# A change to a kernel

A Trainium2 kernel in Tile for eight cores. Each change is traced through the code before it is run; then its result is given, and at the end why.

## The reference

~~~python
import numpy as np
import jax
import jax.numpy as jnp
def _softmax(x, axis=-1):
    return jax.nn.softmax(x, axis=axis)
def _gelu(x):
    return jax.nn.gelu(x, approximate=True)
def _silu(x):
    return jax.nn.silu(x)
def _sigmoid(x):
    return jax.nn.sigmoid(x)
def _layernorm(x, axis=-1, eps=1e-5):
    m = jnp.mean(x, axis=axis, keepdims=True)
    v = jnp.var(x, axis=axis, keepdims=True)
    return (x - m) / jnp.sqrt(v + eps)
def _scatter_add(tgt, idx, src, axis=0):
    return tgt.at[idx].add(src)
def _segment_sum(src, seg, n):
    return jax.ops.segment_sum(src, seg, n)
kernel_name = 'mk_adj_resnorm_d2_adj_64_36567a'
def setup_float32(seed: int = 0):
    np.random.seed(seed)
    _w = jnp.asarray
    def _rec_inputs():
        import jax
        import jax.numpy as jnp
        _gk = jax.random.key(0)
        x = -0.0002928 + 1 * jax.random.normal(jax.random.fold_in(_gk, 1), (8, 2048, 64), jnp.float32)
        _w = (1.0 + jnp.arange(2048, dtype=jnp.float32)) ** -0.5
        _w = _w / _w.mean()
        _pij = jnp.clip(0.00390625 * _w[:, None] * _w[None, :], 0.0, 1.0)
        _a = jax.random.uniform(jax.random.fold_in(_gk, 2), (2048, 2048)) < _pij
        _a = jnp.logical_or(_a, jnp.swapaxes(_a, -1, -2))
        _a = jnp.logical_or(_a, jnp.eye(2048, dtype=bool))
        _af = _a.astype(jnp.float32)
        _af = _af / jnp.maximum(_af.sum(-1, keepdims=True), 1.0)
        adj = _af
        return x, adj
    x, adj = _rec_inputs()
    def _L0_gnn_setup():
        import jax, jax.numpy as jnp
        import numpy as np
        key = jax.random.key(0)
        ks = jax.random.split(key, 5)
        B, N, IN, OUT, K, D = (32, 2048, 64, 64, 3, 16)
        x = jax.random.normal(ks[0], (B, N, IN), dtype=jnp.float32)
        A = jax.random.uniform(ks[1], (N, N), dtype=jnp.float32)
        A = A / jnp.sum(A, axis=-1, keepdims=True)
        embedding = jax.random.normal(ks[2], (N, D), dtype=jnp.float32) * 0.3
        weight = jax.random.normal(ks[3], (D, K, IN, OUT), dtype=jnp.float32) * 0.1
        bias = jax.random.normal(ks[4], (D, OUT), dtype=jnp.float32) * 0.1
        return {'x': x, 'A': A, 'embedding': embedding, 'weight': weight, 'bias': bias}
    _L0_gnn_all = _L0_gnn_setup()
    _L0_gnn_in = {k: v for k, v in _L0_gnn_all.items() if k in ('embedding', 'weight', 'bias', )}
    del _L0_gnn_all
    def _L1_gnn_setup():
        import jax, jax.numpy as jnp
        import numpy as np
        CHEB_K = 3
        EMBED_DIM = 16
        DIM_IN = 64
        DIM_OUT = 64
        key = jax.random.key(0)
        k1, k2, k3, k4, k5 = jax.random.split(key, 5)
        B, N, C, D = (32, 2048, DIM_IN, EMBED_DIM)
        x = jax.random.normal(k1, (B, N, C), dtype=jnp.float32)
        node_embeddings = jax.random.normal(k2, (N, D), dtype=jnp.float32)
        lap = jax.random.normal(k3, (N, N), dtype=jnp.float32) / jnp.sqrt(jnp.float32(N))
        weights_pool = jax.random.normal(k4, (D, CHEB_K + 1, C, DIM_OUT), dtype=jnp.float32) * 0.05
        bias_pool = jax.random.normal(k5, (D, DIM_OUT), dtype=jnp.float32) * 0.05
        return {'x': x, 'node_embeddings': node_embeddings, 'lap': lap, 'weights_pool': weights_pool, 'bias_pool': bias_pool}
    _L1_gnn_all = _L1_gnn_setup()
    _L1_gnn_in = {k: v for k, v in _L1_gnn_all.items() if k in ('node_embeddings', 'weights_pool', 'bias_pool', )}
    del _L1_gnn_all
    return {
        "x": x,
        "adj": adj,
        "L0_gnn_embedding": _L0_gnn_in["embedding"],
        "L0_gnn_weight": _L0_gnn_in["weight"],
        "L0_gnn_bias": _L0_gnn_in["bias"],
        "L1_gnn_node_embeddings": _L1_gnn_in["node_embeddings"],
        "L1_gnn_weights_pool": _L1_gnn_in["weights_pool"],
        "L1_gnn_bias_pool": _L1_gnn_in["bias_pool"],
    }
def reference_float32(x, adj, L0_gnn_embedding, L0_gnn_weight, L0_gnn_bias, L1_gnn_node_embeddings, L1_gnn_weights_pool, L1_gnn_bias_pool):
    import jax
    import jax.numpy as jnp
    def _L0_gnn_ref(x, A, embedding, weight, bias):
        import jax, jax.numpy as jnp
        import numpy as np
        K = weight.shape[1]
        N = A.shape[-2]
        w = jnp.einsum('nd,dkio->nkio', embedding, weight)
        b = jnp.einsum('nd,do->no', embedding, bias)
        As = [jnp.eye(N, dtype=x.dtype)]
        if K > 1:
            As.append(A)
        for _ in range(2, K):
            As.append(2.0 * (A @ As[-1]) - As[-2])
        A_stack = jnp.stack(As, 0)
        x_g = jnp.einsum('knm,bmc->bnkc', A_stack, x)
        out = jnp.einsum('bnki,nkio->bno', x_g, w)
        return out + b
    def _L1_gnn_ref(x, node_embeddings, lap, weights_pool, bias_pool):
        import jax, jax.numpy as jnp
        import numpy as np
        CHEB_K = 3
        EMBED_DIM = 16
        DIM_IN = 64
        DIM_OUT = 64
        N = node_embeddings.shape[0]
        support_set = [jnp.eye(N, dtype=x.dtype), lap]
        for _ in range(2, CHEB_K):
            support_set.append(2.0 * lap @ support_set[-1] - support_set[-2])
        apt = jax.nn.softmax(jax.nn.relu(node_embeddings @ node_embeddings.T), axis=1)
        support_set.append(apt)
        supports = jnp.stack(support_set, axis=0)
        weights = jnp.einsum('nd,dkio->nkio', node_embeddings, weights_pool)
        bias = node_embeddings @ bias_pool
        x_g = jnp.einsum('knm,bmc->bknc', supports, x)
        x_g = jnp.transpose(x_g, (0, 2, 1, 3))
        out = jnp.einsum('bnki,nkio->bno', x_g, weights) + bias
        return out
    x = _layernorm(x + _L0_gnn_ref(x, adj, L0_gnn_embedding, L0_gnn_weight, L0_gnn_bias), axis=-1)
    x = _layernorm(x + _L1_gnn_ref(x, L1_gnn_node_embeddings, adj, L1_gnn_weights_pool, L1_gnn_bias_pool), axis=-1)
    return x
def setup_inputs():
    return {k: jnp.asarray(v).astype(jnp.bfloat16) for k, v in setup_float32(0).items()}
def reference(**inputs):
    out = reference_float32(**{k: v.astype(jnp.float32) for k, v in inputs.items()})
    return jax.tree.map(lambda v: v.astype(jnp.bfloat16), out)
~~~

## The kernel

This version passes the check below. Lines that stand in the diff are not repeated here, as marked.

~~~python
from concourse import mybir
import concourse.bass as bass
from concourse.masks import make_identity
BF = mybir.dt.bfloat16
F32 = mybir.dt.float32
ALU = mybir.AluOpType
AF = mybir.ActivationFunctionType
AX = mybir.AxisListType
GROUPS = [list(range(8))]
def input_shard_spec():
    return {}
class Kern:
    def __init__(self, tc, ins, outs, sb, ps):
        self.tc, self.nc, self.ins, self.out, self.sb, self.ps = tc, tc.nc, ins, outs[0], sb, ps
        self.flip = 0
    def evac(self, out, in_, scale=None, eng=None):
        nc = self.nc
        if eng is None:
            self.flip = (self.flip + 1) % 9
            eng = "s" if self.flip % 2 == 0 or self.flip == 1 else "v"
        if eng == "s":
            if scale is None:
                nc.scalar.copy(out, in_)
            else:
                nc.scalar.activation(out=out, in_=in_, func=AF.Copy, scale=scale)
        else:
            if scale is None:
                nc.vector.tensor_copy(out, in_)
            else:
                nc.vector.tensor_scalar(out=out, in0=in_, scalar1=scale, scalar2=None, op0=ALU.mult)
    def mm_bank(self):
# ... lines 32 to 102 stand in the diff
            nc.gpsimd.memset(self.cmat[64 * q : 64 * q + 64, 64 * q : 64 * q + 64], -1.0 / 64)
        nc.gpsimd.tensor_tensor(out=self.cmat[:], in0=self.cmat[:], in1=self.ident[:], op=ALU.add)
        self.eps = t([128, 1], "eps", F32)
        nc.vector.memset(self.eps[:], 1e-5)
        self.XA = [sb.tile([128, 128, 2, 8], BF, name="XA0", tag="XA"), None]
        self.XB = [sb.tile([128, 64, 2, 2, 8], BF, name="XB0", tag="XB"), None]
        nc.gpsimd.memset(self.XB[0][0:64, :, 1], 0.0)
        nc.gpsimd.memset(self.XB[0][64:128, :, 0], 0.0)
        self.WA = [sb.tile([128, 128, 2, 64], BF, name="WA0", tag="WA"), None]
        self.WB = [t([128, 64, 2, 64], "WB0"), t([128, 128, 2, 64], "WB1")]
        self.AT = t([128, 16, 2, 128], "AT")
# ... lines 114 to 126 stand in the diff
                p[:, 128 * q : 128 * q + 128], rep[:, q].rearrange("p g d -> p (g d)"), self.ident[:]
            )
        self.evac(self.eT[l][:].rearrange("p q j -> p (q j)"), p[:, 0:256], eng="s")
    def embed_B0(self):
        nc, sb = self.nc, self.sb
        rep = sb.tile([64, 2, 4, 2, 16], BF, name="erepB")
        for q in range(2):
            nc.vector.tensor_copy(
                rep[:, q], self.e_ownB[:, :, q].unsqueeze(1).to_broadcast([64, 4, 2, 16])
            )
        p = self.mm_bank_bf()
        for q in range(2):
            nc.tensor.transpose(
# ... lines 140 to 155 stand in the diff
        nc.vector.tensor_copy(rep[:], self.e_all[:].unsqueeze(2).to_broadcast([128, 16, 8, 16]))
        for half in range(2):
            p = self.mm_bank_bf()
            for i in range(8):
                nc.tensor.transpose(
                    p[:, 128 * i : 128 * i + 128],
# ... lines 162 to 171 stand in the diff
                nc.tensor.transpose(pv[:, tt, q], src(q, 4 * t4 + tt), self.ident[:])
        self.evac(dst[:, 4 * t4 : 4 * t4 + 4].rearrange("p t q j -> p (t q j)"), p[:], eng=eng)
    def softmax(self, q):
        nc, sb = self.nc, self.sb
        if q == 0:
            self.P = sb.tile([128, 2, 2048], BF, name="P", tag="P")
            self.mx = sb.tile([128, 2, 5], F32, name="mx")
            self.st = sb.tile([128, 2, 4], F32, name="smst")
            nc.vector.memset(self.mx[:, :, 4:5], 0.0)
        mx, st = self.mx, self.st
        banks = []
        for g in range(4):
            b = self.big_bank()
            nc.tensor.matmul(
                b[:],
                lhsT=self.eT[1][32 * g : 32 * g + 16, q, :],
                rhs=self.eT_all[32 * g : 32 * g + 16, 512 * g : 512 * g + 512],
                start=True, stop=True, tile_position=(32 * g, 0),
            )
            banks.append(b)
        for g in range(4):
            nc.vector.reduce_max(out=mx[:, q, g : g + 1], in_=banks[g][:], axis=AX.X)
        nc.vector.reduce_max(out=st[:, q, 0:1], in_=mx[:, q], axis=AX.X)
        nc.vector.tensor_scalar(
            out=st[:, q, 0:1], in0=st[:, q, 0:1], scalar1=-1.0, scalar2=None, op0=ALU.mult
        )
        nc.scalar.activation(out=st[:, q, 1:2], in_=st[:, q, 0:1], func=AF.Exp)
        for g in range(4):
            nc.scalar.activation(
                out=self.P[:, q, 512 * g : 512 * g + 512], in_=banks[g][:],
                func=AF.Exp, bias=st[:, q, 0:1],
            )
    def softmax_norm(self):
        nc, st = self.nc, self.st
        for q in range(2):
            nc.vector.tensor_scalar(
                out=self.P[:, q], in0=self.P[:, q], scalar1=st[:, q, 1:2], scalar2=None,
                op0=ALU.max, op1=ALU.add, accum_out=st[:, q, 2:3],
            )
            nc.vector.reciprocal(st[:, q, 3:4], st[:, q, 2:3])
# ... lines 212 to 235 stand in the diff
                lhsT=self.wrB[32 * g : 32 * g + 32, :, o + k],
                rhs=self.eTB[32 * g : 32 * g + 32].rearrange("p q a -> p (q a)"),
                start=True, stop=True, tile_position=(32 * g, 0),
            )
        return lambda: self.evac(
# ... lines 241 to 284 stand in the diff
                dst[r0 : r0 + 64, :, :, 2 * bc + b2].rearrange("c j q -> c q j"),
                pv[64 * b2 : 64 * b2 + 64], scale=scale, eng=eng,
            )
    def evac_T0(self, bc, pv, scale, eng):
        for jp in range(2):
            for b2 in range(2):
                self.evac(
                    self.XB[0][64 * jp : 64 * jp + 64, :, jp, :, 2 * bc + b2].rearrange("c a q -> c q a"),
# ... lines 293 to 299 stand in the diff
        w = 256 // pieces
        with tc.collective(replica_groups=GROUPS, shared_outs=[every[:]], sems=2) as cc:
# ... lines 302 to 352 stand in the diff
                nc.tensor.matmul(
                    b[:, 16 * j : 16 * j + 16],
                    lhsT=self.WA[l][:, J].rearrange("p q o -> p (q o)"),
# ... lines 356 to 362 stand in the diff
            n = 16 if l == 0 else 32
            w = 512 // n
            for j in range(n):
                J = n * k + j
                nc.tensor.matmul(
                    b[:, w * j : w * j + w],
                    lhsT=self.WB[l][:, J].rearrange("p q o -> p (q o)"),
                    rhs=self.XB[l][:, J].rearrange("p j q b -> p (j q b)" if l == 0 else "p q b -> p (q b)"),
                    start=False, stop=j == n - 1,
                )
            bv = b[:].rearrange("p (j q b) -> p q b j", q=2, b=8)
            for q in range(2):
                self.evac(yT[64 * q : 64 * q + 64, :, 32 * k : 32 * k + 32], bv[64 * q : 64 * q + 64, q], eng="vsvs"[k])
        res = sb.tile([128, 4, 2, 128], BF, name=f"xn{l}", tag="xn")
        every = sb.tile([128, 8, 4, 256], BF, name="xall", tag="xall")
        with self.tc.collective(replica_groups=GROUPS, shared_outs=[every[:]], sems=4) as cc:
            ps, ss = [], []
            for z in range(4):
                p = self.mm_bank()
                for b in range(2):
                    nc.tensor.matmul(
                        p[:, 128 * b : 128 * b + 128], lhsT=yT[:, 2 * z + b], rhs=self.cmat[:], start=True, stop=True
                    )
                sq = sb.tile([128, 4, 64], BF, name=f"sq{l}{z}", tag=f"sq{z}")
                s_ = sb.tile([128, 3, 4], F32, name=f"ss{l}{z}")
                nc.scalar.activation(out=sq[:], in_=p[:, 0:256].rearrange("p (a c) -> p a c", c=64), func=AF.Square)
                ps.append((p, sq))
                ss.append(s_)
            def stat(z):
                nc.vector.reduce_sum(out=ss[z][:, 0], in_=ps[z][1][:], axis=AX.X)
                nc.scalar.activation(
                    out=ss[z][:, 1], in_=ss[z][:, 0], func=AF.Sqrt, scale=1.0 / 64, bias=self.eps[:]
                )
            def norm(z):
                nc.vector.reciprocal(ss[z][:, 2], ss[z][:, 1])
                nc.vector.tensor_tensor(
                    out=res[:, z].rearrange("p q (b c) -> p b q c", b=2),
                    in0=ps[z][0][:, 0:256].rearrange("p (b q c) -> p b q c", b=2, q=2),
                    in1=ss[z][:, 2].rearrange("p (b q) -> p b q", b=2).unsqueeze(3).to_broadcast([128, 2, 2, 64]),
                    op=ALU.mult,
                )
                self.send(cc, every[:, :, z], res[:, z].rearrange("p q f -> p (q f)"), cc.sems[z])
            stat(0)
            for z in range(4):
                if z < 3:
                    stat(z + 1)
                norm(z)
        return res, every
    def run(self):
        nc, sb = self.nc, self.sb
        self.load()
        self.consts()
        E = mybir.EngineType
        with self.tc.manual_schedule(engines={E.PE, E.Activation, E.DVE, E.Pool, E.SP}):
            self.body()
    def body(self):
        nc, sb = self.nc, self.sb
# ... lines 420 to 482 stand in the diff
                nc.vector.tensor_copy(
                    o[:, 2 * z + b].rearrange("p (R q c) -> p R q c", q=2, c=64),
                    every[:, :, z].rearrange("p R (q b c) -> p R q b c", q=2, b=2)[:, :, :, b],
                )
            nc.sync.dma_start(
                out=self.out[2 * z : 2 * z + 2].rearrange("b (j t) c -> j b (t c)", t=16),
                in_=o[:, 2 * z : 2 * z + 2],
            )
    def eps_junk(self):
        return self.sb.tile([128, 1], F32, name="junk")[:]
def kernel(tc, ins, outs):
    with tc.sbuf_pool(name="sb", bufs=1) as sb, tc.psum_pool(name="ps", bufs=1) as ps:
        Kern(tc, ins, outs, sb, ps).run()
~~~

## The check

Each version is built for the chip and then run in the instruction-level simulator with its race detector on. The run must end, and the outputs must be finite and agree with the reference within bounds. A version can fail by a data race, a semaphore race, a deadlock, NaN or inf, wrong values, a read of memory that it has not written, or a refusal by the build. The simulator fills memory that was never written with NaN and refuses most reads of bytes that still belong to an earlier tile. Tile gives a tile its slot at its first write; tiles of one tag take their slots in the order in which the code first writes them, while other ready work may be reordered; a deadlock over slots is found when the kernel is built.

## Change 1, to the kernel above

~~~diff
--- before.py
+++ after.py
@@ -32,71 +32,81 @@
         return self.ps.tile([128, 512], F32, name="mmb", tag="mm", bufs=4)
     def mm_bank_bf(self):
         return self.ps.tile([128, 1024], BF, name="mmt", tag="mm", bufs=4)
+    def big_bank_bf(self):
+        return self.ps.tile([128, 1024], BF, name="bigt", tag="big", bufs=4)
     def big_bank(self):
         return self.ps.tile([128, 512], F32, name="bigb", tag="big", bufs=4)
     def load(self):
         nc, sb, ins = self.nc, self.sb, self.ins
-        pid = nc.sync.partition_id()
-        own = bass.ds(pid * 2, 2)
         t = lambda shape, name, dt=BF: sb.tile(shape, dt, name=name)
         self.e_all = t([128, 16, 16], "e_all")
         self.e_own = [t([128, 2, 16], "e_own0"), t([128, 2, 16], "e_own1")]
-        self.bias = [t([16, 64], "bias0"), t([16, 64], "bias1")]
+        self.bias = [t([16, 2, 64], "bias0"), t([16, 2, 64], "bias1")]
         self.a_sb = sb.tile([128, 2, 2048], BF, name="a_sb", tag="apt")
         self.x_all = sb.tile([128, 8192], BF, name="x_all", tag="xall")
-        self.xo = sb.tile([128, 8, 2, 64], BF, name="xo", tag="xo")
-        self.wr = t([128, 128, 64], "wr")
+        self.xo = sb.tile([128, 8, 2, 64], BF, name="xo")
+        self.wr = sb.tile([128, 128, 64], BF, name="wr", tag="wr")
         self.wrB = sb.tile([128, 128, 64], BF, name="wrB", tag="wrB")
+        self.e_ownB = t([64, 2, 2, 16], "e_ownB")
         e0, e1 = ins["L0_gnn_embedding"], ins["L1_gnn_node_embeddings"]
-        self.ident = sb.tile([128, 128], BF, name="ident")
-        make_identity(nc, self.ident[:])
-        nc.gpsimd.memset(self.wr[:, 64:128, :], 0.0)
-        nc.gpsimd.memset(self.wrB[:], 0.0)
         W0 = ins["L0_gnn_weight"].rearrange("d k i o -> d (k i) o")
-        W1 = ins["L1_gnn_weights_pool"].rearrange("d k i o -> d (k i) o")
+        self.W1 = ins["L1_gnn_weights_pool"].rearrange("d k i o -> d (k i) o")
         xv = self.x_all[:].rearrange("p (b f) -> p b f", b=8)
-        self.e_ownB = t([64, 2, 2, 16], "e_ownB")
         sync = nc.sync
+        def x_part(b0, b1, eng):
+            eng.dma_start(
+                out=xv[:, b0:b1], in_=ins["x"][b0:b1].rearrange("b (j t) c -> j b (t c)", t=16)
+            )
+        def w0a(g):
+            sync.dma_start(out=self.wr[32 * g : 32 * g + 16], in_=W0[:, 0:128, :])
         nc.scalar.dma_start(out=self.e_all[:], in_=e1.rearrange("(j t) d -> j t d", t=16))
+        x_part(0, 2, nc.scalar)
+        pid = nc.sync.partition_id()
+        own = bass.ds(pid * 2, 2)
         sync.dma_start(out=self.e_own[1][:], in_=e1.rearrange("(j t) d -> j t d", t=16)[:, own, :])
         A = ins["adj"].rearrange("(j t) m -> j t m", t=16)
         for q in range(2):
             sync.dma_start(out=self.a_sb[:, q : q + 1], in_=A[:, bass.ds(pid * 2 + q, 1), :])
-        def x_half(h):
-            sync.dma_start(
-                out=xv[:, 4 * h : 4 * h + 4],
-                in_=ins["x"][4 * h : 4 * h + 4].rearrange("b (j t) c -> j b (t c)", t=16),
-            )
-        x_half(0)
         sync.dma_start(out=self.e_own[0][:], in_=e0.rearrange("(j t) d -> j t d", t=16)[:, own, :])
-        for g in range(4):
-            sync.dma_start(out=self.wr[32 * g : 32 * g + 16], in_=W0[:, 0:128, :])
-            sync.dma_start(out=self.wr[32 * g + 16 : 32 * g + 32, 0:64], in_=W0[:, 128:192, :])
-        x_half(1)
+        x_part(2, 4, sync)
+        for g in range(2):
+            w0a(g)
+        x_part(4, 8, sync)
+        for g in range(2, 4):
+            w0a(g)
         for jp in range(2):
             sync.dma_start(
                 out=self.e_ownB[:, jp], in_=e0.rearrange("(a j t) d -> a j t d", j=2, t=16)[:, jp, own, :]
             )
-        for l, n in ((0, "L0_gnn_bias"), (1, "L1_gnn_bias_pool")):
-            sync.dma_start(out=self.bias[l][:], in_=ins[n][:, :])
         sync.dma_start(
             out=self.xo[:], in_=ins["x"].rearrange("b (j t) c -> j b t c", t=16)[:, :, own, :]
         )
+        for l, n in ((0, "L0_gnn_bias"), (1, "L1_gnn_bias_pool")):
+            for q in range(2):
+                sync.dma_start(out=self.bias[l][:, q], in_=ins[n][:, :])
         for g in range(4):
             for jp in range(2):
                 r = 32 * g + 16 * jp
                 sync.dma_start(out=self.wrB[r : r + 16, 64 * jp : 64 * jp + 64], in_=W0[:, 128:192, :])
-        self.W1 = W1
     def load_W1A(self):
+        self.wr1 = self.sb.tile([128, 128, 64], BF, name="wr1", tag="wr")
         for g in range(4):
-            self.nc.sync.dma_start(out=self.wr[32 * g : 32 * g + 16], in_=self.W1[:, 0:128, :])
-            self.nc.sync.dma_start(out=self.wr[32 * g + 16 : 32 * g + 32, 0:64], in_=self.W1[:, 128:192, :])
+            self.nc.sync.dma_start(out=self.wr1[32 * g : 32 * g + 16], in_=self.W1[:, 0:128, :])
     def load_W1B(self):
+        self.wrB1 = self.sb.tile([128, 128, 64], BF, name="wrB1", tag="wrB")
         for g in range(4):
-            self.nc.sync.dma_start(out=self.wrB[32 * g : 32 * g + 16], in_=self.W1[:, 128:256, :])
+            self.nc.sync.dma_start(out=self.wrB1[32 * g : 32 * g + 16], in_=self.W1[:, 128:256, :])
     def consts(self):
         nc, sb = self.nc, self.sb
         t = lambda shape, name, dt=BF: sb.tile(shape, dt, name=name)
+        self.ident = t([128, 128], "ident")
+        make_identity(nc, self.ident[:])
+        self.mhalf = t([128, 128], "mhalf")
+        nc.gpsimd.tensor_scalar(out=self.mhalf[:], in0=self.ident[:], scalar1=-0.5, scalar2=None, op0=ALU.mult)
+        self.dup = t([64, 2, 64], "dup")
+        nc.gpsimd.tensor_copy(self.dup[:], self.ident[0:64, 0:64].unsqueeze(1).to_broadcast([64, 2, 64]))
+        nc.gpsimd.memset(self.wrB[:], 0.0)
+        self.xq = [t([128, 4, 2, 128], "xq")]
         self.cmat = t([128, 128], "cmat")
         nc.gpsimd.memset(self.cmat[:], 0.0)
         for q in range(2):
@@ -114,13 +124,10 @@
         self.eT = [t([128, 2, 128], "eT0"), t([128, 2, 128], "eT1")]
         self.eTB = t([128, 2, 64], "eTB")
         self.eT_all = t([128, 2048], "eT_all")
-        self.bT = [t([128, 128], "bT0"), t([128, 128], "bT1")]
     def embed_own(self, l):
         nc, sb = self.nc, self.sb
-        rep = sb.tile([128, 2, 4, 32], BF, name=f"erep{l}")
-        src = self.e_own[l][:].unsqueeze(2).to_broadcast([128, 2, 4, 16])
-        nc.vector.tensor_copy(rep[:, :, :, 0:16], src)
-        nc.vector.tensor_scalar(out=rep[:, :, :, 16:32], in0=src, scalar1=-1.0, scalar2=None, op0=ALU.mult)
+        rep = sb.tile([128, 2, 8, 16], BF, name=f"erep{l}")
+        nc.vector.tensor_copy(rep[:], self.e_own[l][:].unsqueeze(2).to_broadcast([128, 2, 8, 16]))
         p = self.mm_bank_bf()
         for q in range(2):
             nc.tensor.transpose(
@@ -140,16 +147,6 @@
                 p[:, 64 * q : 64 * q + 64], rep[:, q].rearrange("a g j d -> a (g j d)"), self.ident[0:64, 0:64]
             )
         self.evac(self.eTB[:].rearrange("p q a -> p (q a)"), p[:, 0:128], eng="s")
-    def bias_T(self, l):
-        nc = self.nc
-        p = self.mm_bank()
-        for q in range(2):
-            nc.tensor.matmul(
-                p[64 * q : 64 * q + 64, 0:128],
-                lhsT=self.bias[l][:], rhs=self.eT[l][0:16, q, :],
-                start=True, stop=True, tile_position=(0, 64 * q),
-            )
-        self.evac(self.bT[l][:], p[:, 0:128], eng="v")
     def embed_all(self):
         nc, sb = self.nc, self.sb
         rep = sb.tile([128, 16, 8, 16], BF, name="erepall", tag="t1all")
@@ -162,10 +159,10 @@
                     rep[:, 8 * half + i].rearrange("p g d -> p (g d)"),
                     self.ident[:],
                 )
-            self.evac(self.eT_all[:, 1024 * half : 1024 * half + 1024], p[:], eng="vs"[half])
-    def transposed_slices(self, src, dst, t4, eng):
-        nc = self.nc
-        p = self.mm_bank_bf()
+            self.evac(self.eT_all[:, 1024 * half : 1024 * half + 1024], p[:], eng="v")
+    def transposed_slices(self, src, dst, t4, eng, bank=None):
+        nc = self.nc
+        p = self.mm_bank_bf() if bank is None else bank
         pv = p[:].rearrange("p (t q j) -> p t q j", t=4, q=2)
         for tt in range(4):
             for q in range(2):
@@ -212,24 +209,23 @@
             nc.gpsimd.tensor_scalar(
                 out=self.P[:, q], in0=self.P[:, q], scalar1=st[:, q, 3:4], scalar2=None, op0=ALU.mult
             )
-    def wgen(self, l, raw, W, g, rows, o, eng):
+    def wgen(self, l, raw, W, g, o, eng):
         nc = self.nc
         b = self.big_bank()
         for k in range(2):
             nc.tensor.matmul(
                 b[:, 256 * k : 256 * k + 256],
-                lhsT=raw[32 * g : 32 * g + rows, :, o + k],
-                rhs=self.eT[l][32 * g : 32 * g + rows].rearrange("p q j -> p (q j)"),
+                lhsT=raw[32 * g : 32 * g + 16, :, o + k],
+                rhs=self.eT[l][32 * g : 32 * g + 16].rearrange("p q j -> p (q j)"),
                 start=True, stop=True, tile_position=(32 * g, 0),
             )
         return lambda: self.evac(
             W[:, :, :, o : o + 2].rearrange("p j q o -> p o q j"),
             b[:].rearrange("p (o q j) -> p o q j", o=2, q=2), eng=eng,
         )
-    def wgen_B0(self, g, i, eng):
-        nc = self.nc
-        b = self.big_bank()
-        o = 16 * g + 4 * i
+    def wgen_B0(self, g, o, eng):
+        nc = self.nc
+        b = self.mm_bank()
         for k in range(4):
             nc.tensor.matmul(
                 b[:, 128 * k : 128 * k + 128],
@@ -241,44 +237,38 @@
             self.WB[0][:, :, :, o : o + 4].rearrange("p a q o -> p o q a"),
             b[:].rearrange("p (o q a) -> p o q a", o=4, q=2), eng=eng,
         )
-    def unit(self, kind, i):
+    def unit(self, kind, i, groups=4):
         e = "svsv"
         if kind == "A0":
-            es = [self.wgen(0, self.wr, self.WA[0], g, 32, 16 * g + 2 * i, e[g]) for g in range(4)]
+            es = [self.wgen(0, self.wr, self.WA[0], g % groups, 8 * i + 2 * g, e[g]) for g in range(4)]
         elif kind == "B0":
-            es = [self.wgen_B0(g, i, e[g]) for g in range(4)]
+            es = [self.wgen_B0((2 * i + g) % 4, 8 * i + 4 * g, e[g]) for g in range(2)]
         elif kind == "B1":
-            es = [self.wgen(1, self.wrB, self.WB[1], g, 16, 16 * g + 2 * i, e[g]) for g in range(4)]
+            es = [self.wgen(1, self.wrB1, self.WB[1], g, 8 * i + 2 * g, e[g]) for g in range(4)]
         else:
-            es = [self.wgen(1, self.wr, self.WA[1], g, 32, 16 * g + 2 * i, e[g]) for g in range(4)]
+            es = [self.wgen(1, self.wr1, self.WA[1], g, 8 * i + 2 * g, e[g]) for g in range(4)]
         for e in es:
             e()
     def fill(self, n=1):
         for _ in range(n):
             if self.filler:
                 self.filler.pop(0)()
-    def units(self, kind, n0, n1):
-        return [lambda i=i: self.unit(kind, i) for i in range(n0, n1)]
-    def own_inputs(self, l, src):
-        nc = self.nc
-        if l == 0:
-            self.resid = [self.sb.tile([128, 128, 8], BF, name=f"resid{i}") for i in range(2)]
-        for h in range(2):
-            p = self.mm_bank_bf()
-            for b in range(4):
-                nc.tensor.transpose(p[:, 128 * b : 128 * b + 128], src(4 * h + b), self.ident[:])
-            pv = p[:, 0:512].rearrange("p (b j) -> p b j", b=4)
+    def units(self, kind, n0, n1, groups=4):
+        return [lambda i=i: self.unit(kind, i, groups) for i in range(n0, n1)]
+    def own_T(self, l, r0, src, h, eng):
+        nc = self.nc
+        p = self.mm_bank_bf()
+        pv = p[:, 0:512].rearrange("p (k q j) -> p k q j", k=2, q=2)
+        for k in range(2):
             for q in range(2):
-                self.evac(
-                    self.XA[l][0:64, :, q, 4 * h : 4 * h + 4].rearrange("c j b -> c b j"),
-                    pv[64 * q : 64 * q + 64], eng="s",
-                )
-            nc.vector.tensor_tensor(
-                out=self.resid[l][:, :, 4 * h : 4 * h + 4].rearrange("p j b -> p b j"),
-                in0=pv,
-                in1=self.bT[l][:].unsqueeze(1).to_broadcast([128, 4, 128]),
-                op=ALU.add,
-            )
+                nc.tensor.transpose(pv[:, k, q], src(2 * h + k, q), self.ident[:])
+        for b2 in range(2):
+            dst = self.XA[l][r0 : r0 + 64, :, :, 4 * h : 4 * h + 4].rearrange("c j q (k b) -> c b k q j", b=2)
+            self.evac(dst[:, b2], pv[64 * b2 : 64 * b2 + 64], eng=eng)
+    def t1_T(self, l, t1, h, eng):
+        self.own_T(l, 64, lambda bc, q: t1[:, bc // 2, q, 128 * (bc % 2) : 128 * (bc % 2) + 128], h, eng)
+    def x_T(self, l, h, eng):
+        self.own_T(l, 0, lambda bc, q: self.xq[l][:, bc, q], h, eng)
     def evac_T(self, dst, r0, bc, pv, scale=None, eng="s"):
         for b2 in range(2):
             self.evac(
@@ -293,7 +283,7 @@
                     pv[64 * b2 : 64 * b2 + 64].rearrange("p q (a j) -> p j q a", j=2)[:, jp],
                     scale=scale, eng=eng,
                 )
-    def natural(self, l, rhs, pieces):
+    def natural(self, l, rhs, pieces, fills):
         nc, tc, sb = self.nc, self.tc, self.sb
         t1 = sb.tile([128, 2, 2, 256], BF, name=f"t1own{l}", tag="t1own")
         every = sb.tile([128, 8, 2, 512], BF, name="t1all", tag="t1all")
@@ -302,51 +292,53 @@
             for h in range(2):
                 ps = [self.mm_bank(), self.mm_bank()]
                 for z in range(pieces):
-                    for q in range(2):
-                        for t in range(16):
+                    for t in range(16):
+                        for q in range(2):
                             nc.tensor.matmul(
                                 ps[q][:, w * z : w * z + w], lhsT=self.AT[:, t, q], rhs=rhs(h, z, t),
                                 start=t == 0, stop=t == 15,
                             )
-                            if t == 7 and pieces == 1:
-                                self.fill()
-                        if z == pieces - 1:
-                            self.evac(t1[:, h, q], ps[q][:, 0:256], eng="sv"[q])
-                        self.fill()
+                        if t == 15 and z == pieces - 1:
+                            for q in range(2):
+                                self.evac(t1[:, h, q], ps[q][:, 0:256], eng="sv"[q])
+                        if (h, z, t) in fills:
+                            self.fill()
                 self.send(cc, every[:, :, h], t1[:, h].rearrange("p q f -> p (q f)"), cc.sems[h])
         return t1, every
-    def t1_T(self, l, t1):
-        for h in range(2):
-            for k in range(2):
-                p = self.mm_bank_bf()
-                pv = p[:, 0:256].rearrange("p (q j) -> p q j", q=2)
-                for q in range(2):
-                    self.nc.tensor.transpose(pv[:, q], t1[:, h, q, 128 * k : 128 * k + 128], self.ident[:])
-                self.evac_T(self.XA[l], 64, 2 * h + k, pv, eng="sv"[k])
     def send(self, cc, dst, src, sem):
         inc = cc.remote_dma_broadcast_einops(dst, src, remote_sem=sem, repeat="R p f -> S p R f")
         cc.wait_inc(sem, inc, acquire=[dst])
-    def hop_T(self, lhs, right, done):
-        nc = self.nc
-        for bc in range(4):
+    def hop_T(self, lhs, right, done, bcs, sub=None):
+        nc = self.nc
+        for bc in bcs:
             p = self.mm_bank()
             pv = p[:, 0:256].rearrange("p (q j) -> p q j", q=2)
+            if sub is not None:
+                for q in range(2):
+                    nc.tensor.matmul(pv[:, q], lhsT=sub[:, bc, q], rhs=self.mhalf[:], start=q == 0, stop=False)
             for t in range(16):
-                nc.tensor.matmul(pv, lhsT=lhs(bc, t), rhs=right[:, t], start=t == 0, stop=t == 15)
+                nc.tensor.matmul(
+                    pv, lhsT=lhs(bc, t), rhs=right[:, t], start=t == 0 and sub is None, stop=t == 15
+                )
                 if t == 7:
                     self.fill()
             done(bc, pv)
             self.fill()
-    def apply_ln(self, l, hop):
-        nc, sb = self.nc, self.sb
-        hop()
-        y = []
+    def apply_A(self, l):
+        nc = self.nc
+        self.y = []
         for k in range(4):
             b = self.big_bank()
             nc.tensor.matmul(
-                b[:], lhsT=self.ident[:],
-                rhs=self.resid[l][:, 32 * k : 32 * k + 32].unsqueeze(2).to_broadcast([128, 32, 2, 8]),
+                b[:], lhsT=self.bias[l][:].rearrange("d q o -> d (q o)"),
+                rhs=self.eT[l][0:16, :, 32 * k : 32 * k + 32].rearrange("d q j -> d j q")
+                .unsqueeze(3).to_broadcast([16, 32, 2, 8]),
                 start=True, stop=False,
+            )
+            nc.tensor.matmul(
+                b[:], lhsT=self.dup[:].rearrange("c q o -> c (q o)"),
+                rhs=self.XA[l][0:64, 32 * k : 32 * k + 32].rearrange("c j q b -> c (j q b)"),
+                start=False, stop=False,
             )
             for j in range(32):
                 J = 32 * k + j
@@ -356,7 +348,10 @@
                     rhs=self.XA[l][:, J].rearrange("p q b -> p (q b)"),
                     start=False, stop=False,
                 )
-            y.append(b)
+            self.y.append(b)
+    def apply_ln(self, l):
+        nc, sb = self.nc, self.sb
+        y = self.y
         yT = sb.tile([128, 8, 128], BF, name=f"yT{l}", tag="yT")
         for k in range(4):
             b = y[k]
@@ -420,63 +415,77 @@
         self.embed_own(1)
         self.embed_all()
         self.softmax(0)
+        self.embed_own(0)
         for t4 in range(4):
-            self.transposed_slices(lambda q, t: self.a_sb[:, q, t::16], self.AT, t4, "sv"[t4 % 2])
-        self.embed_own(0)
+            self.transposed_slices(lambda q, t: self.a_sb[:, q, t::16], self.AT, t4, "svvv"[t4])
         xv = self.x_all[:].rearrange("p (b t c) -> p b t c", b=8, t=16)
-        self.filler = [lambda: self.softmax(1)] + self.units("A0", 0, 7)
-        t1o, t1 = self.natural(0, lambda h, z, t: xv[:, 4 * h : 4 * h + 4, t, :], 1)
+        self.filler = (
+            self.units("A0", 0, 4, 2) + [lambda: self.softmax(1)] + self.units("A0", 4, 8)
+        )
+        t1o, t1 = self.natural(
+            0, lambda h, z, t: xv[:, 4 * h : 4 * h + 4, t, :], 1,
+            [(0, 0, 7), (0, 0, 15), (1, 0, 3), (1, 0, 7), (1, 0, 11), (1, 0, 15)],
+        )
+        self.embed_B0()
+        self.fill(99)
+        self.load_W1A()
+        for z in range(4):
+            nc.gpsimd.tensor_copy(
+                self.xq[0][:, z].rearrange("p q (b c) -> p q b c", b=2),
+                self.xo[:, 2 * z : 2 * z + 2].rearrange("p b q c -> p q b c"),
+            )
+        for h in range(2):
+            self.x_T(0, h, "sv"[h])
+        self.t1_T(0, t1o, 0, "s")
+        self.t1_T(0, t1o, 1, "v")
         self.softmax_norm()
         nc.scalar.activation(out=self.eps_junk(), in_=self.eps[:], func=AF.Sqrt)
-        self.embed_B0()
         self.PT = sb.tile([128, 16, 2, 128], BF, name="PT", tag="apt")
-        PTs = [
-            lambda t4=t4: self.transposed_slices(
-                lambda q, t: self.P[:, q, 128 * t : 128 * t + 128], self.PT, t4, "sv"[t4 % 2]
-            )
-            for t4 in range(4)
-        ]
-        def own0():
-            for l in range(2):
-                self.bias_T(l)
-            self.own_inputs(0, lambda b: self.xo[:, b].rearrange("p q c -> p (q c)"))
-        def load1():
-            self.load_W1A()
-            self.load_W1B()
-        self.filler += self.units("A0", 7, 8)
-        self.filler += [lambda: self.t1_T(0, t1o), own0]
-        self.filler += self.units("B0", 0, 4) + [load1, PTs[0]]
+        def PTs(t4, eng, bank=None):
+            self.transposed_slices(
+                lambda q, t: self.P[:, q, 128 * t : 128 * t + 128], self.PT, t4, eng, bank
+            )
         halves = lambda every: lambda bc, t: every[
             :, t // 2, bc // 2, 256 * (t % 2) + 128 * (bc % 2) : 256 * (t % 2) + 128 * (bc % 2) + 128
         ]
-        hop0 = lambda: self.hop_T(halves(t1), self.AT, lambda bc, pv: self.evac_T0(bc, pv, 2.0, "sv"[bc % 2]))
-        xn, x1 = self.apply_ln(0, hop0)
+        hop0 = lambda bcs: self.hop_T(
+            halves(t1), self.AT, lambda bc, pv: self.evac_T0(bc, pv, 2.0, "sv"[bc % 2]), bcs, self.xq[0]
+        )
+        self.filler = self.units("B0", 0, 3)
+        hop0(range(0, 2))
+        self.apply_A(0)
+        self.filler += self.units("B0", 3, 8) + [self.load_W1B]
+        hop0(range(2, 4))
+        self.fill(99)
+        PTs(0, "s")
+        PTs(1, "v")
+        xn, x1 = self.apply_ln(0)
+        self.xq.append(xn)
         self.XA[1] = sb.tile([128, 128, 2, 8], BF, name="XA1", tag="XA")
         self.XB[1] = sb.tile([128, 128, 2, 8], BF, name="XB1", tag="XB")
         self.WA[1] = sb.tile([128, 128, 2, 64], BF, name="WA1", tag="WA")
-        self.filler += PTs[1:] + self.units("B1", 0, 8)
-        self.fill(7)
-        self.filler += self.units("A1", 0, 8)
+        PTs(2, "s", self.big_bank_bf())
+        PTs(3, "v", self.big_bank_bf())
+        self.filler = self.units("A1", 0, 8) + self.units("B1", 0, 8)
+        self.fill(1)
         t1o, t1 = self.natural(
-            1, lambda h, z, t: x1[:, t // 2, 2 * h + z, 128 * (t % 2) : 128 * (t % 2) + 128], 2
-        )
-        xc = sb.tile([128, 8, 2, 64], BF, name="xc", tag="xo")
-        for z in range(4):
-            nc.gpsimd.tensor_copy(
-                xc[:, 2 * z : 2 * z + 2].rearrange("p b q c -> p q b c"),
-                xn[:, z].rearrange("p q (b c) -> p q b c", b=2),
-            )
+            1, lambda h, z, t: x1[:, t // 2, 2 * h + z, 128 * (t % 2) : 128 * (t % 2) + 128], 2,
+            [(h, z, t) for h in range(2) for z in range(2) for t in (7, 15)],
+        )
         self.hop_T(
             lambda bc, t: x1[:, t // 2, bc, 128 * (t % 2) : 128 * (t % 2) + 128],
-            self.PT, lambda bc, pv: self.evac_T(self.XB[1], 64, bc, pv, eng="sv"[bc % 2]),
+            self.PT, lambda bc, pv: self.evac_T(self.XB[1], 64, bc, pv, eng="sv"[bc % 2]), range(4),
         )
         self.fill(99)
-        self.t1_T(1, t1o)
-        self.own_inputs(1, lambda b: xc[:, b].rearrange("p q c -> p (q c)"))
-        hop1 = lambda: self.hop_T(
-            halves(t1), self.AT, lambda bc, pv: self.evac_T(self.XB[1], 0, bc, pv, 2.0, "sv"[bc % 2])
-        )
-        xn, every = self.apply_ln(1, hop1)
+        for h in range(2):
+            self.x_T(1, h, "sv"[h])
+            self.t1_T(1, t1o, h, "sv"[h])
+        self.apply_A(1)
+        self.hop_T(
+            halves(t1), self.AT,
+            lambda bc, pv: self.evac_T(self.XB[1], 0, bc, pv, 2.0, "sv"[bc % 2]), range(4), self.xq[1],
+        )
+        xn, every = self.apply_ln(1)
         o = sb.tile([128, 8, 1024], BF, name="ost", tag="wrB")
         for z in range(4):
             for b in range(2):
~~~

### Trace

1. The hunks, in order.
 - `load`: `big_bank_bf` is added under tag "big". `bias` becomes [16,2,64]. `wr` gets a tag, the memsets of `wr[:, 64:128]` and `wrB` leave `load`, the second `wr` rows (16..31) are no longer loaded, and x is split into parts.
 - `load_W1A/B`: new tiles `wr1` and `wrB1` under tags "wr" and "wrB".
 - `consts`: takes over `ident`, adds `mhalf`, `dup` and `xq`, and holds `nc.gpsimd.memset(self.wrB[:], 0.0)`. `bT` goes.
 - `embed_own`: plain 8-fold repeat. `bias_T` goes.
 - `wgen`, `wgen_B0`, `unit`: K=16, new o numbering, B0 in "mm" banks.
 - `own_inputs` and `resid` become `own_T`, `x_T`, `t1_T`.
 - `natural`, `hop_T`: fill lists, `sub` matmuls with `mhalf`.
 - `apply_A` is split from `apply_ln`. `body` is reordered.

2. `wr` without its memset: does a matmul read unwritten rows? `wgen` reads `raw[32 * g : 32 * g + 16, :, o + k]`, and `w0a(g)` writes exactly rows 32g..32g+15, all 128 of dim 1. The last o is 8*7+2*3=62, with k=1 giving 63. Units 0..3 with groups=2 use only g=0,1. Every byte read has its writer.

3. `wrB`: who zeroes it, and when? `wgen_B0` reads all 32 rows `self.wrB[32 * g : 32 * g + 32, :, o + k]`. The DMAs write rows r=32g+16jp .. +16, columns 64jp..64jp+63 only, so g=0, jp=0 covers rows 0..15, columns 0..63, and jp=1 covers rows 16..31, columns 64..127. The other two blocks need zeros, which the memset supplies, so no unwritten read arises.

4. The order of that memset against the DMAs. In the old code the memset stood in `load` ahead of `sync.dma_start(out=self.wrB[r : r + 16, 64 * jp : 64 * jp + 64], ...)`. In the new code those eight DMAs are the last lines of `load`, and the memset is in `consts`. `run`, which no hunk alters, has `self.load()` and then `self.consts()`. Both write the same tile `self.wrB`; `consts` makes no new tile. Tile tracks the write-after-write in code order, so the memset of all 128 rows by 128 by 64 waits for the DMAs and then overwrites them with zero.

5. Does anything load `wrB` again before its use? `load_W1B` writes `wrB1`, a later tile, after the B0 units. No other line writes W0[:,128:192]: the old copy in `wr` rows 16..31 is removed too. So for unit B0 i=0 (o=0,4), i=3 (o=24,28) and i=7 (o=56,60) the stationary operand is all zero, and `WB[0]` is written as zero throughout. Nothing is racing: the access pair is ordered, only in the destructive direction.

6. What is lost? `evac_T0` with scale 2.0 on A·t1 − x/2 puts 2A(Ax) − x into `XB[0]`. Its product with `WB[0]`, the k=2 Chebyshev term, is now zero. The generated weights have a scale of about 0.3·0.1·√16 = 0.12. Over 64 channels with x near 1, the −x·W2 part alone is about 1 per element, as large as the residual x. The layernorm does not remove it. Layer 1 takes the wrong activations. All values remain finite.

7. Could something fail sooner, in space over slots? `wr1` is first written after `self.fill(99)` has issued every A0 unit, the readers of `wr`. `load_W1B` is queued after B0 units 3..7: `hop0(range(2, 4))` pops four entries, and the following `fill(99)` pops the rest. `apply_A(0)` holds four "big" banks across that hop, but B0 now draws two "mm" banks while the hop holds one, three of four. `PTs(2, ...)` takes a big bank only after `apply_ln(0)` has evacuated y. No cycle over slots shows.

8. Accumulation in `hop_T`: `start=q == 0` on the first half, then q=1 with start False in the same bank. The PSUM page of the Trainium skill states that the first flag clears the bits of the whole 2 KiB bank over the written quadrants, so q=1 overwrites and the 16 later matmuls add. In `natural`, `ps[0]` and `ps[1]` are separate tiles, so interleaving q does not clear the other's sum. In `apply_A` the opening matmul covers all 512 columns with start, and later ones add.

9. New operands. The bias matmul: K=16, lhsT 16 by 128, rhs 16×32×2×8 = 512 columns, one bank. `dup` is 64 by 128 against XA rows 0..63. The output row 64q+o is selected per q by the existing `bv` evacuation, which discards cross terms. `xq[0]` is copied from `xo` by GpSimd, SBUF to SBUF, before `x_T` and the hop. `xq[1]` is `xn`, and its slot under tag "xn" is retaken in `apply_ln(1)`, after the last read in the hop. `mhalf` and `dup` come from `ident`, built just above them on GpSimd. Legal and written.

10. Space: `bT` (512 bytes) and `resid` (4096 bytes) leave, while `xq`, `mhalf`, `dup` and the doubled biases add about 2.8 KiB. Growth is negative, so no sum is needed.

11. Weighing: the only fault found is the memset in `consts` that erases the loaded W0 k=2 weights. It is certain on every schedule because the write order is enforced. No read of unwritten data, bank shortage or illegal operand precedes it in the printed lines. The forecast is a run that ends with finite outputs that disagree with the reference, the k=2 term of layer 0 being absent.

Verdict before the run: it gives wrong values (chance of passing: 4 in 100).

### Result

The version gave wrong values.

~~~text
AssertionError: relative error 5.335308e-01 > 2e-2
assert 0.5335308422003123 < 0.02
~~~

## Trying a fix

Steps 4 to 6 found this fault. The relative error 5.335308e-01 against the bound 2e-2 fits `WB[0]` generated from a `wrB` that the memset in `consts` zeroed after its eight W0 loads, so layer 0 has no k=2 term. The zeros must be written before those loads.

~~~diff
--- before.py
+++ after.py
@@ -49,4 +49,5 @@
         self.wrB = sb.tile([128, 128, 64], BF, name="wrB", tag="wrB")
         self.e_ownB = t([64, 2, 2, 16], "e_ownB")
+        nc.gpsimd.memset(self.wrB[:], 0.0)
         e0, e1 = ins["L0_gnn_embedding"], ins["L1_gnn_node_embeddings"]
         W0 = ins["L0_gnn_weight"].rearrange("d k i o -> d (k i) o")
@@ -106,5 +107,4 @@
         self.dup = t([64, 2, 64], "dup")
         nc.gpsimd.tensor_copy(self.dup[:], self.ident[0:64, 0:64].unsqueeze(1).to_broadcast([64, 2, 64]))
-        nc.gpsimd.memset(self.wrB[:], 0.0)
         self.xq = [t([128, 4, 2, 128], "xq")]
         self.cmat = t([128, 128], "cmat")
~~~

With the memset in `load`, before the eight `wrB` copies in code order, each copy waits for the zeros and then overwrites its own block of 16 rows by 64 columns. The other blocks stay zero, as `wgen_B0` needs. No tile or byte is added, and `ident` no longer has to precede anything in `load`. The remaining risk is a second value fault hidden by the large error, or a race in the left-out lines; the index checks of the new units and of `own_T` show none. Chance of passing: 90 in 100.

The patched version passed the check.

The run confirms that the zeros and the eight loads in this order bring the error within bounds; the patched version was not run on a chip. It cures the fault and gives up only the place of the memset in `consts`. The loads now wait for the memset, where the memset had waited for them. The forecast's "no longer has to precede anything" misleads: no printed line of `load` ever read `ident`. Its risk of a race "in the left-out lines" is also misplaced: every range of lines marked in the kernel stands in the diff.

## Why change 1 failed

The order of the code and Tile's rule for two writes decide the case: `run` calls `self.load()` before `self.consts()`, and Tile keeps two writes to the same bytes of one tile in code order, so the later one stays. Before change 1 the memset of `wrB` stood in `load` ahead of the DMAs, which then overwrote only their own blocks and left zeros in the others.

A chip would be harmed too, since the zeroing is the kernel's own ordered write; not run there.

The trace in hindsight. The forecast was right. Step 4 decided it, by following the order of the writes from `load` to `consts`. Step 5 showed that no later line refills the tile, and step 6 sized the loss: 0.3·0.1·√16 is 0.12, and times √64 it is about 1. The first result confirms finite but wrong values. The bank and slot counts of step 7, the accumulation of step 8 and the new operands of step 9 also stand in the patched version, which passes.

To carry over. When a change moves a zeroing memset to another function, check in the callers' order that it still precedes every load of bytes that it covers, because an ordered memset after the load erases that data without any race report.
